# A change to a kernel

A Trainium2 kernel in raw Bass. Each change is traced through the code before it is run; then its result is given, and at the end why.

## The inputs

From the reference program:

~~~python
kernel_name = 'mk_flamingo_gated_d1_seqx_r8_d6c229'
~~~

The reference program's inputs, by name, type and shape:

~~~text
x: float32 [4, 256, 256]
ctx_2048: float32 [4, 256, 256]
g_xattn: float32 [1]
g_ffn: float32 [1]
L0_ffn_gate_w: float32 [8, 256]
L0_ffn_shared_gate_w: float32 [1, 256]
L0_ffn_wg: float32 [8, 176, 256]
L0_ffn_wu: float32 [8, 176, 256]
L0_ffn_wd: float32 [8, 256, 176]
L0_ffn_swg: float32 [704, 256]
L0_ffn_swu: float32 [704, 256]
L0_ffn_swd: float32 [256, 704]
~~~

## The kernel

This version passes the check below. Parts that the changes do not touch are left out, as marked.

~~~python
from contextlib import ExitStack
import concourse.bass as bass
from concourse import mybir
P = 128
B, S, D = 4, 256, 256
T = B * S
TILES = T // P
HALVES = 2
HT = TILES // HALVES
HN = HT * P
HB = B // HALVES
BT = S // P
KC = D // P
E, TOP = 8, 4
EI, SI = 176, 704
ROWS = E * EI + SI
FULL = ROWS // P
LAST = ROWS - FULL * P
UNITS = FULL + 1
MOE = E * EI // P
assert E * EI % P == 0
SHORT = UNITS - MOE - 1
ORDER = [*range(MOE, UNITS), *range(MOE)]
SEGMENTS = [[(e, max(e * EI - c * P, 0), min((e + 1) * EI - c * P, P)) for e in range(E)
             if e * EI < (c + 1) * P and (e + 1) * EI > c * P] for c in range(MOE)]
RING = 12
G = E + 1
GP = G + 1
GU = 2 * KC * P
WC = GU + D
GUL = KC * P
LN_EPS = 1e-5
FP8_MAX, ACT_EPS, W_EPS = 448.0, 1e-4, 1e-6
MAGIC = 2.0 ** 20
EXP_BITS = 0x7F800000
LEAST = 1.5 * 2.0 ** -6
F32, F32R = mybir.dt.float32, mybir.dt.float32r
BF16, I32 = mybir.dt.bfloat16, mybir.dt.int32
ALU = mybir.AluOpType
ACT = mybir.ActivationFunctionType
AX = mybir.AxisListType
def flamingo_gated_block(nc, xs, ctx_t, g_x, g_f, gate_t, w_full, w_last, out_t):
    rows_dram = nc.dram_tensor("rows_dram", (HALVES, G, HN), F32).ap()
    with ExitStack() as stack:
        def sb(name, shape, dt=F32):
            return stack.enter_context(nc.sbuf_tensor(name, shape, dt))
        def sem(name):
            return stack.enter_context(nc.semaphore(name))
        x = sb("x", [P, TILES, D])
        xc = sb("xc", [P, TILES, KC, P])
        xm = sb("xm", [P, TILES, KC, P], BF16)
        xq = sb("xq", [P, TILES, KC, P], BF16)
        xqt = sb("xqt", [P, B, KC, S], BF16)
        cw = sb("cw", [P, B, KC, 2, P])
        cm = sb("cm", [P, B, KC, 2, P], BF16)
        c_exp = sb("c_exp", [P, KC * 2 * P])
        cq = sb("cq", [P, B, KC, 2 * P], BF16)
        y2 = sb("y2", [P, TILES, D])
        x1 = x
        x1t = sb("x1t", [P, KC, T])
        h_hi = sb("h_hi", [P, KC, T], F32R)
        h_lo = sb("h_lo", [P, KC, T], F32R)
# ... lines 63 to 85 left out
        CB = HB * KC * 2
# ... lines 87 to 91 left out
        scl_c = sb("scl_c", [P, HALVES, CB])
# ... lines 93 to 106 left out
        rank = sb("rank", [P, HT, E])
        wsum = sb("wsum", [P, HT, 2])
        comb = sb("comb", [P, HT, G])
        comb_rows = sb("comb_rows", [G, HN])
        eye = sb("eye", [P, P])
        eye_b = sb("eye_b", [P, P], BF16)
        bank = [stack.enter_context(nc.psum_tensor(f"bank{i}", [P, HN], F32)) for i in range(8)]
        GATE = bank[0]
        UP = bank[1:3]
        OUT = bank[3:5]
        P0, P1, P2 = bank[5:8]
        BLK = (P0, P0)
        QT = (GATE, OUT[0])
        ATT = ((UP[0], UP[1]), None, (P0, P2), (P0, P2))
# ... lines 121 to 124 left out
        LOGIT = (P0, P1)
        LOGIT_T = (P2, P0)
        COMBT = (P1, P2)
# ... lines 128 to 138 left out
        factors_filled = sem("factors_filled")
        consts, ident_filled, gate_zeroed = sem("consts"), sem("ident_filled"), sem("gate_zeroed")
        tanh_done, gate_hi_done, gate_split = sem("tanh_done"), sem("gate_hi_done"), sem("gate_split")
        dve_did = sem("dve_did")
        ctx_amax, ctx_amax_t, ctx_blk = sem("ctx_amax"), sem("ctx_amax_t"), sem("ctx_blk")
        ctx_spread, ctx_scales = sem("ctx_spread"), sem("ctx_scales")
        ctx_scaled = sem("ctx_scaled")
        magic_done = sem("magic_done")
        cq_ready = [sem(f"cq_ready{b}") for b in range(B)]
        deq_parts, deq_ready = sem("deq_parts"), sem("deq_ready")
        logits_ready, logits_copied, logits_t = sem("logits_ready"), sem("logits_copied"), sem("logits_t")
        lg_ready, ex_in_ready, ex_ready = sem("lg_ready"), sem("ex_in_ready"), sem("ex_ready")
        comb_done, comb_psum, rows_ready = sem("comb_done"), sem("comb_psum"), sem("rows_ready")
        mean_ready, mean1_ready = sem("mean_ready"), sem("mean1_ready")
        var_ready, root_ready, centred = sem("var_ready"), sem("root_ready"), sem("centred")
        mul_x_ready, x_scaled = sem("mul_x_ready"), sem("x_scaled")
        xq_ready, xqt_psum, xqt_ready = sem("xq_ready"), sem("xqt_psum"), sem("xqt_ready")
# ... lines 156 to 170 left out
        def attended(b):
            return (1, 3, 4, 5)[b]
        def att_view(b, k, jj):
            return ATT1[jj][k][:, 0:D] if b == 1 else ATT[b][k][:, jj * D:(jj + 1) * D]
        def tiles(b):
            return range(BT * b, BT * (b + 1))
        def tile_slice(b):
            return slice(BT * b, BT * (b + 1))
        def qt_view(b):
            return QT[b][:].bitcast(BF16)[:, 0:KC * S].rearrange("p (k t) -> p k t", k=KC)
        def a_slot(n):
            return 2 if n == 2 * UNITS - 1 else n % 2
        def d_of(w, last, n):
            return last[:] if n == 2 * UNITS - 1 else w[:, n % 2, GU:WC]
        def d_hi(n, k):
            return d_of(w_hi, d_hi_last, n)[:, k * P:(k + 1) * P]
        def d_lo(n, k):
            return d_of(w_lo, d_lo_last, n)[:, k * P:(k + 1) * P]
        def number(h, i):
            return UNITS * h + i
        def ups(n):
            return n + 1 - (n // UNITS) - (1 if n % UNITS >= SHORT else 0)
        def mixes(n):
            return MOE * (n // UNITS) + max(0, n % UNITS - SHORT)
        block = stack.enter_context(nc.Block())
        @block.sync
        def _(sp):
            def load_x(b):
                sp.dma_start(x[:, tile_slice(b), :], xs[:, tile_slice(b), :]).then_inc(x_landed[b], 16)
            def load_w(n):
                c, slot = ORDER[n % UNITS], n % RING
                if n >= RING:
                    sp.wait_ge(d_lo_done, n - RING + 1)
                    sp.wait_ge(gu_lo_done, n - RING + 1)
                if c < FULL:
                    sp.dma_start(w_raw[:, slot, :], w_full[c]).then_inc(w_landed[slot], 16)
                else:
                    sp.dma_start(w_raw[:, slot, 0:GUL + D], w_last).then_inc(w_landed[slot], 16)
            def spread_rows(h):
                sp.wait_ge(rows_ready, h + 1)
                sp.dma_start(rows_dram[h], comb_rows[:]).then_inc(rows_stored, 16)
                sp.wait_ge(rows_stored, 16 * (h + 1))
                if h == 1:
                    sp.wait_ge(out_read, 2)
                sp.dma_start(sg_b[:], rows_dram[h, E:G, :].to_broadcast((P, HN))).then_inc(sg_landed, 16)
                for c in range(MOE):
                    if h == 1:
                        sp.wait_ge(mixed_done, c + 1)
                    for e, lo, hi in SEGMENTS[c]:
                        sp.dma_start(mix_b[lo:hi, c, :], rows_dram[h, e:e + 1, :].to_broadcast((hi - lo, HN)))\
                            .then_inc(mix_landed[c], 16)
            def transpose_xq(b):
                sp.wait_ge(xq_ready, b + 1)
                for jj, j in enumerate(tiles(b)):
                    for k in range(KC):
                        sp.dma_start(xqt[:, b, k, jj * P:(jj + 1) * P], xq[:, j, k, :], transpose=True).then_inc(xqt_landed[b - HB], 16)
            for b in range(HB):
                sp.dma_start(x[:, BT * b:BT * b + 1, :], xs[:, BT * b:BT * b + 1, :]).then_inc(x_landed[b], 16)
                sp.dma_start(cw[:, b, 0], ctx_t[:, b, 0]).then_inc(ctx_landed[b], 16)
            sp.wait_ge(gate_zeroed, 1)
            sp.dma_start(gate_raw[:, :, 0:GP], gate_t).then_inc(gate_w_landed, 16)
            sp.dma_start(g_raw[:, 0:1], g_x.to_broadcast((P, 1))).then_inc(gates_landed, 16)
            sp.dma_start(g_raw[:, 1:2], g_f.to_broadcast((P, 1))).then_inc(gates_landed, 16)
            load_w(0)
            load_w(1)
            load_x(2)
            load_x(3)
            for b in (2, 3):
                sp.dma_start(cw[:, b], ctx_t[:, b]).then_inc(ctx_landed[b], 16)
            for n in range(2, RING):
                load_w(n)
# ... lines 242 to 249 left out
            for k in range(KC):
                sp.wait_ge(fin_done, k + 1)
                sp.dma_start(out_t[k, :, 0:HN], fin[:, k, :]).then_inc(stored, 16)
            load_w(RING + UNITS + 1)
            spread_rows(1)
            for n in range(RING + UNITS + 2, 2 * UNITS):
                load_w(n)
            sp.wait_ge(fin_done, KC + 1)
            sp.dma_start(out_t[0, :, HN:T], fin[:, 0, :]).then_inc(stored, 16)
            sp.wait_ge(fin_done, KC + 2)
            sp.dma_start(out_t[1, :, HN:HN + S], fin[:, 1, 0:S]).then_inc(stored, 16)
            sp.wait_ge(stored, 16 * (HALVES * KC + 1))
        @block.gpsimd
        def _(pool):
            nc.gpsimd.memzero(gate_raw[:]).then_inc(gate_zeroed, 1)
            nc.gpsimd.memset(eye[:], 0.0).then_inc(ident_filled, 1)
            nc.gpsimd.memset(factors[:, 0, :], 1.0)
            nc.gpsimd.memset(factors[:, 1, :], (ACT_EPS / FP8_MAX) ** 2)
            nc.gpsimd.memset(halves[:, 0, :], -0.5)
            nc.gpsimd.memset(halves[:, 1, :], 0.5).then_inc(factors_filled, 1)
            pool.wait_ge(ident_filled, 1)
            nc.gpsimd.affine_select(out=eye[:], in_=eye[:], compare_op=ALU.not_equal, fill=1.0, base=0,
                                    pattern=[[-1, P]], channel_multiplier=1).then_inc(ident_filled, 1)
            nc.gpsimd.memset(earlier[:], 0.0).then_inc(ident_filled, 1)
            nc.gpsimd.memset(blk_w[:], 0.0)
            pool.wait_ge(ident_filled, 3)
            nc.gpsimd.affine_select(out=earlier[:], in_=earlier[:], compare_op=ALU.is_ge, fill=1.0, base=0,
                                    pattern=[[-1, E], [1, E]], channel_multiplier=0)
            nc.gpsimd.tensor_copy(eye_b[:], eye[:]).then_inc(consts, 1)
            def roots(b):
                pool.wait_ge(var_ready, b + 1)
                nc.gpsimd.tensor_tensor(root[:, b], ve[:, b], halves[:], ALU.pow).then_inc(root_ready, 1)
            def dequant_parts(h):
                bs = slice(HB * h, HB * (h + 1))
                pool.wait_ge(mul_x_ready, HB * (h + 1))
                nc.gpsimd.tensor_tensor(deq_x[:, bs], safe_x[:, HT * h:HT * (h + 1)].rearrange("p (b j) k -> p b j k", b=HB),
                                        root[:, bs, 0, :].unsqueeze(3).to_broadcast((P, HB, BT, KC)), ALU.mult)
                pool.wait_ge(ctx_scales, h + 1)
                pool.wait_ge(tanh_done, 1)
                nc.gpsimd.tensor_scalar(back_g[:, h, :], safe_c[:, h, :], -1.0 / FP8_MAX, g_tanh[:, 0:1], ALU.mult, ALU.mult)\
                    .then_inc(deq_parts, 1)
            def dequant_scales(h):
                by_batch = (P, HB, BT, 2)
                back = back_g[:, h, :].rearrange("p (b k n) -> p b k n", b=HB, k=KC)
                pool.wait_ge(deq_parts, h + 1)
                for k in range(KC):
                    last = nc.gpsimd.tensor_tensor(
                        deq[:, HT * h:HT * (h + 1), k, :].rearrange("p (b j) n -> p b j n", b=HB),
                        deq_x[:, HB * h:HB * (h + 1), :, k].unsqueeze(3).to_broadcast(by_batch),
                        back[:, :, k, :].unsqueeze(2).to_broadcast(by_batch), ALU.mult)
                last.then_inc(deq_ready, 1)
            def inverse_std1(b):
                pool.wait_ge(var1_ready, b + 1)
                nc.gpsimd.tensor_tensor(rstd1[:, tile_slice(b)], ve1[:, tile_slice(b)], halves[:, 0, :], ALU.pow)\
                    .then_inc(rstd1_ready, 1)
            def residual_sum_0():
                pool.wait_ge(part0_done, 1)
                pool.wait_ge(res0_ready, 1)
                for j in tiles(0):
                    nc.gpsimd.tensor_tensor(x1[:, j, :], x1[:, j, :], y2[:, j, :], ALU.add).then_inc(x1_ready[0], 1)
            def low_gu(n):
                cols = GUL if n % UNITS == SHORT else GU
                pool.wait_ge(gu_hi_done, n + 1)
                nc.gpsimd.tensor_tensor(w_lo[:, n % 2, 0:cols], w_raw[:, n % RING, 0:cols],
                                        w_hi[:, n % 2, 0:cols].bitcast(F32), ALU.subtract).then_inc(gu_lo_done, 1)
            def low_first(which):
                cols = slice(which * KC * P, (which + 1) * KC * P)
                pool.wait_ge(gu_hi_done, 1)
                nc.gpsimd.tensor_tensor(w_lo[:, 0, cols], w_raw[:, 0, cols], w_hi[:, 0, cols].bitcast(F32), ALU.subtract)\
                    .then_inc(gate_lo_done if which == 0 else gu_lo_done, 1)
            def low_d(n):
                at = GUL if n % UNITS == SHORT else GU
                pool.wait_ge(d_hi_done, n + 1)
                nc.gpsimd.tensor_tensor(d_of(w_lo, d_lo_last, n), w_raw[:, n % RING, at:at + D],
                                        d_of(w_hi, d_hi_last, n).bitcast(F32), ALU.subtract).then_inc(d_lo_done, 1)
            def low_gate_w():
                pool.wait_ge(gate_hi_done, 1)
                nc.gpsimd.tensor_tensor(gate_hl[:, :, GP:2 * GP], gate_raw[:, :, 0:GP], gate_hl[:, :, 0:GP].bitcast(F32),
                                        ALU.subtract).then_inc(gate_split, 1)
            def weights(n):
                low_gu(n + 1)
                low_d(n)
            roots(0)
            roots(1)
            dequant_parts(0)
            dequant_scales(0)
            pool.wait_ge(cq_ready[1], 1)
            low_first(0)
            residual_sum_0()
            low_gate_w()
            inverse_std1(0)
            inverse_std1(1)
            pool.wait_ge(y2_ready, 2)
            low_first(1)
            weights(0)
            weights(1)
            weights(2)
# ... lines 347 to 376 left out
        def _(a):
            for b in range(HB):
                a.dma_start(x[:, BT * b + 1:BT * (b + 1), :], xs[:, BT * b + 1:BT * (b + 1), :])\
                    .then_inc(x_second_landed[b], 16)
                a.dma_start(cw[:, b, 1], ctx_t[:, b, 1]).then_inc(ctx_landed[b], 16)
            a.preload_act_table(ACT.Silu)
            def centre(b):
                a.wait_ge(mean_ready, b + 1)
                for j in tiles(b):
                    last = nc.scalar.activation(xc[:, j].rearrange("p k c -> p (k c)"), x[:, j, :], ACT.Identity,
                                                scale=-1.0, bias=mv[:, 0, j, 0:1])
                last.then_inc(centred, 1)
            def scale_ctx(b):
                h, per = b // HB, 2 * KC
                a.wait_ge(ctx_scales, h + 1)
                for i in range(per):
                    at = (b % HB) * per + i
                    last = nc.scalar.activation(cw[:, b, i // 2, i % 2, :], cw[:, b, i // 2, i % 2, :], ACT.Copy,
                                                scale=scl_c[:, h, at:at + 1])
                last.then_inc(ctx_scaled, 1)
            def scale_x(b):
                a.wait_ge(mul_x_ready, b + 1)
                for j in tiles(b):
                    for k in range(KC):
                        last = nc.scalar.activation(xc[:, j, k, :], xc[:, j, k, :], ACT.Copy, scale=mul_x[:, j, k:k + 1])
                last.then_inc(x_scaled, 1)
            def magic_x(b):
                a.wait_ge(x_scaled, b + 1)
                nc.scalar.activation(xm[:, tile_slice(b)], xc[:, tile_slice(b)], ACT.Abs, scale=MAGIC).then_inc(magic_done, 1)
            def magic_ctx(b):
                a.wait_ge(ctx_scaled, b + 1)
                nc.scalar.activation(cm[:, b], cw[:, b], ACT.Abs, scale=MAGIC).then_inc(magic_done, 1)
            def copy_xqt(b):
                a.wait_ge(xqt_psum, b + 1)
                nc.scalar.activation(xqt[:, b], qt_view(b), ACT.Copy).then_inc(xqt_ready, 1)
            def residual0(b):
                a.wait_ge(deq_ready, b // HB + 1)
                for jj, j in enumerate(tiles(b)):
                    a.wait_ge(att_ready, attended(b) - (1 if b == 1 and jj == 0 else 0))
                    for n in range(2):
                        ns = slice(n * P, (n + 1) * P)
                        last = nc.scalar.activation(y2[:, j, ns], att_view(b, 0, jj)[:, ns], ACT.Copy, scale=deq[:, j, 0, n:n + 1])
                last.then_inc(res0_ready, 1)
            def copy_x1t(b):
                a.wait_ge(x1t_psum, KC * (b + 1))
                nc.scalar.activation(x1t[:, :, b * S:(b + 1) * S], X1T[b][:].rearrange("p (k t) -> p k t", k=KC), ACT.Copy)\
                    .then_inc(x1t_copied, 1)
            def high_h(b):
                a.wait_ge(y2t_psum, KC * (b + 1))
                nc.scalar.activation(h_hi[:, :, b * S:(b + 1) * S], Y2T[b][:].rearrange("p (k t) -> p k t", k=KC), ACT.Copy)\
                    .then_inc(h_hi_done, 1)
            def high_h_by_blocks(b):
                ts = slice(b * S, (b + 1) * S)
                for k, done in enumerate((h_hi_first, h_hi_done)):
                    a.wait_ge(y2t_psum, KC * b + k + 1)
                    nc.scalar.activation(h_hi[:, k, ts], Y2T1[k][:, 0:S], ACT.Copy).then_inc(done, 1)
            def high_gate_w():
                a.wait_ge(gate_w_landed, 16)
                nc.scalar.activation(gate_hl[:], gate_raw[:], ACT.Copy).then_inc(gate_hi_done, 1)
            def copy_logits(h):
                a.wait_ge(logits_ready, h + 1)
                nc.scalar.activation(lg_rows[:], LOGIT[h][:], ACT.Copy).then_inc(logits_copied, 1)
            def exp_router(h):
                a.wait_ge(ex_in_ready, h + 1)
                nc.scalar.activation(ex[:], ex_in[:], ACT.Exp).then_inc(ex_ready, 1)
            def copy_comb(h):
                a.wait_ge(comb_psum, h + 1)
                if h == 1:
                    a.wait_ge(rows_stored, 16)
                nc.scalar.activation(comb_rows[:], COMBT[h][0:G, :], ACT.Copy).then_inc(rows_ready, 1)
            def high_gu(n):
                cols = GUL if n % UNITS == SHORT else GU
                a.wait_ge(w_landed[n % RING], 16 * (n // RING + 1))
                if n >= 2:
                    if (n - 2) % UNITS == SHORT:
                        a.wait_ge(gate_done, n - 1)
                    else:
                        a.wait_ge(up_done, ups(n - 2))
                nc.scalar.activation(w_hi[:, n % 2, 0:cols], w_raw[:, n % RING, 0:cols], ACT.Copy).then_inc(gu_hi_done, 1)
            def high_d(n):
                at = GUL if n % UNITS == SHORT else GU
                nc.scalar.activation(d_of(w_hi, d_hi_last, n), w_raw[:, n % RING, at:at + D], ACT.Copy)\
                    .then_inc(d_hi_done, 1)
            def silu_unit(n):
                i = n % UNITS
                a.wait_ge(gate_done, n + 1)
                if i < SHORT:
                    nc.scalar.activation(silu[:, n % 2, :], GATE[:], ACT.Silu).then_inc(silu_done, 1)
                elif i == SHORT:
                    nc.scalar.activation(silu[0:LAST, n % 2, :], UP[n % 2][0:LAST, :], ACT.Silu).then_inc(silu_done, 1)
                else:
                    nc.scalar.activation(GATE[:], GATE[:], ACT.Silu).then_inc(silu_done, 1)
            def high_a(n):
                rows = LAST if n % UNITS == SHORT else P
                a.wait_ge(act_done, n + 1)
                nc.scalar.activation(a_hi[0:rows, a_slot(n), :], UP[n % 2][0:rows, :], ACT.Copy).then_inc(a_hi_done, 1)
            def front(n):
                if n + 1 < 2 * UNITS:
                    high_gu(n + 1)
            def middle(n):
                silu_unit(n)
                high_d(n)
            def unit(n):
                front(n)
                middle(n)
                high_a(n)
            centre(0)
            scale_x(0)
            centre(1)
            a.wait_ge(gates_landed, 32)
            nc.scalar.activation(g_tanh[:], g_raw[:], ACT.Tanh).then_inc(tanh_done, 1)
            magic_x(0)
            scale_ctx(0)
            scale_x(1)
            magic_x(1)
            copy_xqt(0)
            scale_ctx(1)
            magic_ctx(1)
            high_gu(0)
            copy_xqt(1)
            residual0(0)
            high_gate_w()
            residual0(1)
            high_d(0)
            high_gu(1)
            copy_x1t(0)
            copy_x1t(1)
            high_h(0)
            high_h_by_blocks(1)
            copy_logits(0)
# ... lines 507 to 593 left out
        def _(v):
            steps = [0]
            def did(ins):
                steps[0] += 1
                ins.then_inc(dve_did, 1)
                return steps[0]
            def after(step):
                v.wait_ge(dve_did, step)
            def max_ctx(b):
                v.wait_ge(ctx_landed[b], 32 if b < HB else 16)
                per = 2 * KC
                nc.vector.tensor_reduce(amax_c[:, b // HB, (b % HB) * per:(b % HB + 1) * per],
                                        cw[:, b].rearrange("p k n c -> p (k n) c"),
                                        op=ALU.max, axis=AX.X, apply_absolute_value=True).then_inc(ctx_amax, 1)
            def moments(which, src, b, done, step=None):
                if step is None:
                    for j in tiles(b):
                        last = nc.vector.bn_stats(bn[:, which, j, :], src[:, j, :])
                    step = did(last)
                after(step)
                for j in tiles(b):
                    last = nc.vector.bn_aggr(mv[:, which, j, :], bn[:, which, j, :])
                last.then_inc(done, 1)
            def sums_x(j, landed):
                v.wait_ge(landed, 16)
                return did(nc.vector.bn_stats(bn[:, 0, j, :], x[:, j, :]))
            def stats_x(b, step=None):
                if step is None:
                    v.wait_ge(x_landed[b], 16)
                moments(0, x, b, mean_ready, step)
                v.wait_ge(mean_ready, b + 1)
                nc.vector.scalar_tensor_tensor(ve[:, b], mv[:, 0, tile_slice(b), 1].unsqueeze(1).to_broadcast((P, 2, BT)), LN_EPS,
                                               factors[:], ALU.add, ALU.mult).then_inc(var_ready, 1)
            def block_max_ctx(h):
                v.wait_ge(ctx_amax_t, h + 1)
                largest = nc.vector.tensor_reduce(blk_c[:, h:h + 1], BLK[h][0:CB, 0:P], op=ALU.max, axis=AX.X)
                if h == 0:
                    largest.then_inc(ctx_blk, 1)
                    return
                after(did(largest))
                nc.vector.tensor_copy(blk_w[0:CB, :], blk_c[:, h:h + 1].to_broadcast((CB, P))).then_inc(ctx_blk, 1)
            def scales_ctx(h):
                v.wait_ge(ctx_spread, h + 1)
                safe = did(nc.vector.tensor_scalar(safe_c[:, h, :], BLK[h][:, P:P + CB], W_EPS, None, ALU.max))
                after(safe)
                after(did(nc.vector.reciprocal(scl_c[:, h, :], safe_c[:, h, :])))
                nc.vector.tensor_scalar(scl_c[:, h, :], scl_c[:, h, :], FP8_MAX, None, ALU.mult).then_inc(ctx_scales, 1)
            def flat(t):
                return t.rearrange("p a b c -> p (a b c)")
            def views_x(b):
                js = tile_slice(b)
                return flat(xc[:, js]), flat(xm[:, js]), flat(xq[:, js])
            def views_ctx(b):
                return flat(cw[:, b]), flat(cm[:, b]), cq[:, b].rearrange("p k c -> p (k c)")
            def power_of_two_ctx0():
                v.wait_ge(ctx_scaled, 1)
                val, mag, _ = views_ctx(0)
                after(did(nc.vector.tensor_scalar(c_exp[:].bitcast(I32), val.bitcast(I32), EXP_BITS, None, ALU.bitwise_and)))
                after(did(nc.vector.tensor_scalar(mag, c_exp[:], 1.5 * MAGIC, LEAST * MAGIC, ALU.mult, ALU.max)))
            def rounded(views, magics, done):
                val, mag, out = views
                v.wait_ge(magic_done, magics)
                after(did(nc.vector.scalar_tensor_tensor(val, mag, LEAST * MAGIC, val, ALU.max, ALU.add)))
                nc.vector.scalar_tensor_tensor(out, mag, LEAST * MAGIC, val, ALU.max, ALU.subtract).then_inc(done, 1)
            def max_x(b):
                v.wait_ge(centred, b + 1)
                return did(nc.vector.tensor_reduce(amax_x[:, tile_slice(b), :], xc[:, tile_slice(b)],
                                                   op=ALU.max, axis=AX.X, apply_absolute_value=True))
            def scales_x(b, amax_step):
                js = tile_slice(b)
                v.wait_ge(root_ready, b + 1)
                after(amax_step)
                after(did(nc.vector.scalar_tensor_tensor(safe_x[:, js], amax_x[:, js], 1.0 / FP8_MAX,
                                                         root[:, b, 1, :].unsqueeze(2).to_broadcast((P, BT, KC)),
                                                         ALU.mult, ALU.max)))
                nc.vector.reciprocal(mul_x[:, js], safe_x[:, js]).then_inc(mul_x_ready, 1)
            def residual1(b):
                v.wait_ge(deq_ready, b // HB + 1)
                for jj, j in enumerate(tiles(b)):
                    v.wait_ge(att_ready, attended(b) - (1 if b == 1 and jj == 0 else 0))
                    for n in range(2):
                        ns = slice(n * P, (n + 1) * P)
                        last = nc.vector.scalar_tensor_tensor(x1[:, j, ns], att_view(b, 1, jj)[:, ns],
                                                              deq[:, j, 1, n:n + 1], x[:, j, ns], ALU.mult, ALU.add)
                if b == 0:
                    last.then_inc(part0_done, 1)
                    return None
                return did(last)
            def residual_sum(b, step):
                after(step)
                v.wait_ge(res0_ready, b + 1)
                nc.vector.tensor_tensor(x1[:, tile_slice(b), :], x1[:, tile_slice(b), :], y2[:, tile_slice(b), :], ALU.add)\
                    .then_inc(x1_ready[b], 1)
            def stats_x1(b):
                if b == 0:
                    for jj, j in enumerate(tiles(0)):
                        v.wait_ge(x1_ready[0], jj + 1)
                        step = did(nc.vector.bn_stats(bn[:, 1, j, :], x1[:, j, :]))
                else:
                    v.wait_ge(x1_ready[b], 1)
                    step = None
                moments(1, x1, b, mean1_ready, step)
                v.wait_ge(mean1_ready, b + 1)
                nc.vector.tensor_scalar(ve1[:, tile_slice(b)], mv[:, 1, tile_slice(b), 1], LN_EPS, None, ALU.add)\
                    .then_inc(var1_ready, 1)
            def norm_x1(b):
                v.wait_ge(rstd1_ready, b + 1)
                for j in tiles(b):
                    last = nc.vector.tensor_scalar(y2[:, j, :], x1[:, j, :], mv[:, 1, j, 0:1], rstd1[:, j:j + 1],
                                                   ALU.subtract, ALU.mult)
                    if b == 1 and j < BT * b + 1:
                        last.then_inc(y2_first, 1)
                last.then_inc(y2_ready, 1)
            def low_h(b):
                ts = slice(b * S, (b + 1) * S)
                v.wait_ge(h_hi_done, b + 1)
                nc.vector.tensor_tensor(h_lo[:, :, ts], Y2T[b][:].rearrange("p (k t) -> p k t", k=KC),
                                        h_hi[:, :, ts].bitcast(F32), ALU.subtract).then_inc(h_lo_done, 1)
            def low_h_by_blocks(b):
                ts = slice(b * S, (b + 1) * S)
                v.wait_ge(h_hi_first, 1)
                nc.vector.tensor_tensor(h_lo[:, 0, ts], Y2T1[0][:, 0:S], h_hi[:, 0, ts].bitcast(F32), ALU.subtract)
                v.wait_ge(h_hi_done, b + 1)
                nc.vector.tensor_tensor(h_lo[:, 1, ts], Y2T1[1][:, 0:S], h_hi[:, 1, ts].bitcast(F32), ALU.subtract)\
                    .then_inc(h_lo_done, 1)
# ... lines 719 to 734 left out
            def route_rank(equal):
                after(equal)
                after(did(nc.vector.tensor_tensor(eq[:], eq[:], earlier[:].unsqueeze(1).to_broadcast((P, HT, E, E)), ALU.mult)))
                after(did(nc.vector.tensor_tensor(gt[:], gt[:], eq[:], ALU.add)))
                return did(nc.vector.tensor_reduce(rank[:], gt[:], op=ALU.add, axis=AX.X))
            def route_weigh(h, ranked):
                after(ranked)
                v.wait_ge(ex_ready, h + 1)
                if h == 1:
                    v.wait_ge(comb_psum, h)
                chosen = did(nc.vector.scalar_tensor_tensor(comb[:, :, 0:E], rank[:], TOP - 0.5, ex[:, :, 0:E], ALU.is_lt, ALU.mult))
                nc.vector.tensor_scalar(wsum[:, :, 1], ex[:, :, E], 1.0, None, ALU.add)
                after(chosen)
                after(did(nc.vector.tensor_reduce(wsum[:, :, 0:1], comb[:, :, 0:E], op=ALU.add, axis=AX.X)))
                after(did(nc.vector.reciprocal(wsum[:], wsum[:])))
                nc.vector.tensor_tensor(comb[:, :, 0:E], comb[:, :, 0:E], wsum[:, :, 0:1].to_broadcast((P, HT, E)), ALU.mult)
                nc.vector.tensor_copy(comb[:, :, E:G], wsum[:, :, 1:2]).then_inc(comb_done, 1)
            def mixed(n):
                c = ORDER[n % UNITS]
                v.wait_ge(silu_done, n + 1)
                v.wait_ge(mix_landed[c], 16 * len(SEGMENTS[c]) * (n // UNITS + 1))
                nc.vector.tensor_tensor(silu[:, n % 2, :], GATE[:], mix_b[:, c, :], ALU.mult).then_inc(mixed_done, 1)
# ... lines 757 to 768 left out
            def low_a(n):
                v.wait_ge(a_hi_done, n + 1)
                if n % UNITS == SHORT:
                    nc.vector.tensor_tensor(a_hi[LAST:2 * LAST, n % 2, :], UP[n % 2][0:LAST, :],
                                            a_hi[0:LAST, n % 2, :].bitcast(F32), ALU.subtract).then_inc(a_lo_done, 1)
                else:
                    nc.vector.tensor_tensor(a_lo[:, a_slot(n), :], UP[n % 2][:], a_hi[:, a_slot(n), :].bitcast(F32),
                                            ALU.subtract).then_inc(a_lo_done, 1)
            def acts(n):
                if n % UNITS > SHORT:
                    mixed(n)
                gated(n)
            def unit(n):
                acts(n)
                low_a(n)
            def weigh_shared(h):
                v.wait_ge(sg_landed, 16 * (h + 1))
                if h == 1:
                    v.wait_ge(stored, 16 * KC)
                for k in range(KC):
                    v.wait_ge(out_done, 2 * KC * h + k + 1)
                    nc.vector.tensor_tensor(fin[:, k, :], OUT[k][:], sg_b[:], ALU.mult).then_inc(out_read, 1)
            def add_shared(h, k):
                v.wait_ge(out_read, KC * h + k + 1)
                xt = x1t[:, k, h * HN:(h + 1) * HN]
                return did(nc.vector.scalar_tensor_tensor(xt, fin[:, k, :], g_tanh[:, 1:2], xt, ALU.mult, ALU.add))
# ... lines 795 to 806 left out
            def finish(h, added):
                for k in range(KC):
                    after(added[k])
                    v.wait_ge(out_done, 2 * KC * h + KC + k + 1)
                    nc.vector.scalar_tensor_tensor(fin[:, k, :], OUT[k][:], g_tanh[:, 1:2], x1t[:, k, h * HN:(h + 1) * HN],
                                                   ALU.mult, ALU.add).then_inc(fin_done, 1)
            sums_x(1, x_second_landed[0])
            sums_0 = sums_x(0, x_landed[0])
# ... lines 815 to 821 left out
            max_ctx(1)
            v.wait_ge(consts, 1)
            block_max_ctx(0)
            max_1 = max_x(1)
            scales_ctx(0)
            scales_x(1, max_1)
            rounded(views_x(0), 1, xq_ready)
            power_of_two_ctx0()
            rounded(views_ctx(0), 1, cq_ready[0])
            rounded(views_x(1), 2, xq_ready)
            rounded(views_ctx(1), 3, cq_ready[1])
            residual1(0)
            part_1 = residual1(1)
            stats_x1(0)
            residual_sum(1, part_1)
            stats_x1(1)
            norm_x1(0)
# ... lines 839 to 864 left out
            acts(6)
            weigh_shared(0)
            low_a(6)
            acts(7)
            low_a(7)
            acts(8)
            rounded(views_ctx(2), 4, cq_ready[2])
            low_a(8)
            acts(9)
            rounded(views_x(2), 5, xq_ready)
            low_a(9)
            acts(10)
            rounded(views_x(3), 6, xq_ready)
            low_a(10)
            acts(11)
            rounded(views_ctx(3), 7, cq_ready[3])
            low_a(11)
            acts(12)
            part_2 = residual1(2)
            low_a(12)
            residual_sum(2, part_2)
            stats_x1(2)
# ... lines 887 to 928 left out
        def _(pe):
            def ctx_block_max(h):
                pe.wait_ge(ctx_amax, HB * (h + 1))
                if h == 0:
                    pe.wait_ge(consts, 1)
                else:
                    pe.wait_ge(logits_copied, 1)
                nc.tensor.transpose(BLK[h][0:CB, 0:P], amax_c[:, h, :], eye[:]).then_inc(ctx_amax_t, 1)
            def ctx_spread_max(h):
                pe.wait_ge(ctx_blk, h + 1)
                if h == 0:
                    nc.tensor.matmul(BLK[h][:, P:P + CB], blk_c[:, h:h + 1].to_broadcast((CB, P)), eye[0:CB, 0:CB],
                                     start=True, stop=True).then_inc(ctx_spread, 1)
                else:
                    nc.tensor.matmul(BLK[h][:, P:P + CB], blk_w[:], eye[:, 0:CB], start=True, stop=True).then_inc(ctx_spread, 1)
            def transpose_xq(b):
                pe.wait_ge(xq_ready, b + 1)
                view = qt_view(b)
                for jj, j in enumerate(tiles(b)):
                    for k in range(KC):
                        last = nc.tensor.transpose(view[:, k, jj * P:(jj + 1) * P], xq[:, j, k, :], eye_b[:])
                last.then_inc(xqt_psum, 1)
            def attend(b):
                if b < HB:
                    pe.wait_ge(xqt_ready, b + 1)
                else:
                    pe.wait_ge(xqt_landed[b - HB], 16 * BT * KC)
                pe.wait_ge(cq_ready[b], 1)
                if b == 2:
                    pe.wait_ge(ctx_scales, 2)
                    pe.wait_ge(lg_ready, 1)
                if b == 3:
                    pe.wait_ge(x1_ready[2], 1)
                for k in range(KC):
                    for jj in range(BT):
                        last = nc.tensor.matmul(att_view(b, k, jj), xqt[:, b, k, jj * P:(jj + 1) * P],
                                                cq[:, b, k, :], start=True, stop=True)
                last.then_inc(att_ready, 1)
            def attend_by_tiles(b):
                pe.wait_ge(xqt_ready, b + 1)
                pe.wait_ge(cq_ready[b], 1)
                for jj in range(BT):
                    for k in range(KC):
                        last = nc.tensor.matmul(att_view(b, k, jj), xqt[:, b, k, jj * P:(jj + 1) * P],
                                                cq[:, b, k, :], start=True, stop=True)
                    last.then_inc(att_ready, 1)
            def transpose_tokens(b, src, dst, done):
                for k in range(KC):
                    for jj, j in enumerate(tiles(b)):
                        last = nc.tensor.transpose(dst[b][:, k * S + jj * P:k * S + (jj + 1) * P], src[:, j, k * P:(k + 1) * P], eye[:])
                    last.then_inc(done, 1)
            def transpose_x1(b):
                pe.wait_ge(x1_ready[b], BT if b == 0 else 1)
                transpose_tokens(b, x1, X1T, x1t_psum)
            def transpose_y2(b):
                pe.wait_ge(y2_ready, b + 1)
                if b == 2:
                    pe.wait_ge(x1t_copied, 3)
                transpose_tokens(b, y2, Y2T, y2t_psum)
            def transpose_y2_by_blocks(b):
                pe.wait_ge(y2_first, 1)
                for jj, j in enumerate(tiles(b)):
                    if jj == 1:
                        pe.wait_ge(y2_ready, b + 1)
                    for k in range(KC):
                        done = nc.tensor.transpose(Y2T1[k][:, jj * P:(jj + 1) * P], y2[:, j, k * P:(k + 1) * P], eye[:])
                        if jj == 1:
                            done.then_inc(y2t_psum, 1)
            def three_passes(out, w, x_of, start, stop):
                blocks = len(w)
                for k in range(blocks):
                    for i, (a, b) in enumerate(((0, 0), (0, 1), (1, 0))):
                        last = nc.tensor.matmul(out, w[k][a], x_of[k][b], start=(start and k == 0 and i == 0),
                                                stop=(stop and k == blocks - 1 and i == 2))
                return last
            def tokens(h):
                ts = slice(h * HN, (h + 1) * HN)
                return [(h_hi[:, k, ts], h_lo[:, k, ts]) for k in range(KC)]
            def w_gu(n, which):
                at = which * KC * P
                return [(w_hi[:, n % 2, at + k * P:at + (k + 1) * P], w_lo[:, n % 2, at + k * P:at + (k + 1) * P])
                        for k in range(KC)]
            def router(h):
                pe.wait_ge(h_hi_done, HB * (h + 1))
                pe.wait_ge(h_lo_done, HB * h + 1)
                ts = slice(h * HN, (h + 1) * HN)
                for k in range(KC):
                    nc.tensor.matmul(LOGIT[h][:], gate_hl[:, k, :], h_hi[:, k, ts], start=(k == 0), stop=False)
                pe.wait_ge(h_lo_done, HB * (h + 1))
                for k in range(KC):
                    last = nc.tensor.matmul(LOGIT[h][:], gate_hl[:, k, :], h_lo[:, k, ts], start=False, stop=(k == KC - 1))
                last.then_inc(logits_ready, 1)
# ... lines 1021 to 1040 left out
            def transpose_logits(h):
                pe.wait_ge(logits_copied, h + 1)
                if h == 1:
                    pe.wait_ge(x1t_copied, 4)
                for jj in range(HT):
                    last = nc.tensor.transpose(LOGIT_T[h][:, jj * P:(jj + 1) * P], lg_rows[:, jj * P:(jj + 1) * P], eye[:])
                last.then_inc(logits_t, 1)
            def transpose_comb(h):
                pe.wait_ge(comb_done, h + 1)
                for jj in range(HT):
                    last = nc.tensor.transpose(COMBT[h][0:G, jj * P:(jj + 1) * P], comb[:, jj, :], eye[:])
                last.then_inc(comb_psum, 1)
            def keep_clock_up(count):
                for _ in range(count):
                    nc.tensor.matmul(GATE[:], eye_b[:], xqt[:, 0].rearrange("p k t -> p (k t)"), start=True, stop=True)
# ... lines 1056 to 1069 left out
            def up(n):
                if n % UNITS == SHORT:
                    return
                if n >= 2:
                    pe.wait_ge(a_lo_done, n - 1)
                three_passes(UP[n % 2][:], w_gu(n, 1), tokens(n // UNITS), True, True).then_inc(up_done, 1)
            def down(n):
                h, i = n // UNITS, n % UNITS
                start, stop = i in (0, SHORT + 1), i in (SHORT, UNITS - 1)
                pe.wait_ge(d_lo_done, n + 1)
                if start:
                    if i == 0 and h == 1:
                        pe.wait_ge(fin_done, KC)
                    if i == SHORT + 1:
                        pe.wait_ge(out_read, KC * (h + 1))
                if i == SHORT:
                    pe.wait_ge(a_lo_done, n + 1)
                    for k in range(KC):
                        nc.tensor.matmul(OUT[k][:], d_hi(n, k), a_hi[:, a_slot(n), :], start=start, stop=False)
                        nc.tensor.matmul(OUT[k][:], d_lo(n, k), a_hi[:, a_slot(n), :], start=False, stop=stop)\
                            .then_inc(out_done, 1)
                    return
                pe.wait_ge(a_hi_done, n + 1)
                nc.tensor.matmul(OUT[0][:], d_hi(n, 0), a_hi[:, a_slot(n), :], start=start, stop=False)
                nc.tensor.matmul(OUT[0][:], d_lo(n, 0), a_hi[:, a_slot(n), :], start=False, stop=False)
                nc.tensor.matmul(OUT[1][:], d_hi(n, 1), a_hi[:, a_slot(n), :], start=start, stop=False)
                pe.wait_ge(a_lo_done, n + 1)
                done = nc.tensor.matmul(OUT[0][:], d_hi(n, 0), a_lo[:, a_slot(n), :], start=False, stop=stop)
                if stop:
                    done.then_inc(out_done, 1)
                nc.tensor.matmul(OUT[1][:], d_lo(n, 1), a_hi[:, a_slot(n), :], start=False, stop=False)
                done = nc.tensor.matmul(OUT[1][:], d_hi(n, 1), a_lo[:, a_slot(n), :], start=False, stop=stop)
                if stop:
                    done.then_inc(out_done, 1)
            def down_block(n, k, stop=False):
                pe.wait_ge(d_lo_done, n + 1)
                pe.wait_ge(a_hi_done, n + 1)
                nc.tensor.matmul(OUT[k][:], d_hi(n, k), a_hi[:, a_slot(n), :], start=False, stop=False)
                nc.tensor.matmul(OUT[k][:], d_lo(n, k), a_hi[:, a_slot(n), :], start=False, stop=False)
                pe.wait_ge(a_lo_done, n + 1)
                done = nc.tensor.matmul(OUT[k][:], d_hi(n, k), a_lo[:, a_slot(n), :], start=False, stop=stop)
                if stop:
                    done.then_inc(out_done, 1)
            def unit(n):
                gate(n)
                up(n)
                down(n - 1)
            ctx_block_max(0)
            ctx_spread_max(0)
            transpose_xq(0)
            attend(0)
            transpose_xq(1)
            keep_clock_up(2)
            attend_by_tiles(1)
            keep_clock_up(9)
            transpose_x1(0)
            keep_clock_up(4)
            transpose_x1(1)
# ... lines 1128 to 1135 left out
            transpose_logits(0)
            three_passes(UP[0][:], w[1:], tokens(0)[1:], False, True).then_inc(up_done, 1)
            unit(1)
            unit(2)
# ... lines 1140 to 1194 left out
def kernel(**inputs):
# ... lines 1196 to 1206 left out
    def cols(w, chunks, rows):
        return w.reshape(chunks, rows, KC, P).transpose(0, 3, 2, 1).reshape(chunks, P, KC * rows)
# ... lines 1209 to 1217 left out
    args = [nc.dram_tensor(n, v.shape, mybir.dt.from_np(v.dtype), kind="ExternalInput").ap() for n, v in arrays.items()]
    out_t = nc.dram_tensor("out_t", (KC, P, T), F32, kind="ExternalOutput").ap()
# ... lines 1220 to 1224 left out
~~~

## The check

Each version is built for the chip and then run in the instruction-level simulator with its race detector on. The run must end, and the outputs must be finite and agree with the reference within bounds. A version can fail by a data race, a semaphore race, a deadlock, NaN or inf, wrong values, a read of memory that it has not written, or a refusal by the build. The simulator fills memory that was never written with NaN and refuses most reads of bytes that still belong to an earlier tile. The race detector takes semaphore waits and drains, with what follows from them, as order. Queue order serves between TensorE's matmuls and transposes, except in the row-tile case below; on another engine it does not order a compute instruction's write after an earlier compute instruction's read, whatever the distance. It also counts as data races, when nothing orders them, two engines on one PSUM bank and 32-partition quadrant, reads included; two matmuls from different row tiles of one tiling mode into one bank and quadrant; and two Pool instructions in which different Q7 cores both read or both write the same 16 partitions, the cores being counted from each operand's start partition. A wait on an engine's compute instruction covers its earlier compute instructions. Most reads of SBUF or PSUM bytes last written under another tensor's name are refused, padding included.

## Change 1, to the kernel above

~~~diff
--- before.py
+++ after.py
@@ -32,7 +32,6 @@
 LN_EPS = 1e-5
 FP8_MAX, ACT_EPS, W_EPS = 448.0, 1e-4, 1e-6
 MAGIC = 2.0 ** 20
-EXP_BITS = 0x7F800000
 LEAST = 1.5 * 2.0 ** -6
 F32, F32R = mybir.dt.float32, mybir.dt.float32r
 BF16, I32 = mybir.dt.bfloat16, mybir.dt.int32
@@ -53,7 +52,6 @@
         xqt = sb("xqt", [P, B, KC, S], BF16)
         cw = sb("cw", [P, B, KC, 2, P])
         cm = sb("cm", [P, B, KC, 2, P], BF16)
-        c_exp = sb("c_exp", [P, KC * 2 * P])
         cq = sb("cq", [P, B, KC, 2 * P], BF16)
         y2 = sb("y2", [P, TILES, D])
         x1 = x
@@ -110,6 +108,7 @@
         comb_rows = sb("comb_rows", [G, HN])
         eye = sb("eye", [P, P])
         eye_b = sb("eye_b", [P, P], BF16)
+        minus_eye = sb("minus_eye", [P, P])
         bank = [stack.enter_context(nc.psum_tensor(f"bank{i}", [P, HN], F32)) for i in range(8)]
         GATE = bank[0]
         UP = bank[1:3]
@@ -142,8 +141,8 @@
         dve_did = sem("dve_did")
         ctx_amax, ctx_amax_t, ctx_blk = sem("ctx_amax"), sem("ctx_amax_t"), sem("ctx_blk")
         ctx_spread, ctx_scales = sem("ctx_spread"), sem("ctx_scales")
-        ctx_scaled = sem("ctx_scaled")
-        magic_done = sem("magic_done")
+        ctx_scaled = [sem(f"ctx_scaled{b}") for b in range(B)]
+        magic_done, clamped, x_summed = sem("magic_done"), sem("clamped"), sem("x_summed")
         cq_ready = [sem(f"cq_ready{b}") for b in range(B)]
         deq_parts, deq_ready = sem("deq_parts"), sem("deq_ready")
         logits_ready, logits_copied, logits_t = sem("logits_ready"), sem("logits_copied"), sem("logits_t")
@@ -176,8 +175,6 @@
             return range(BT * b, BT * (b + 1))
         def tile_slice(b):
             return slice(BT * b, BT * (b + 1))
-        def qt_view(b):
-            return QT[b][:].bitcast(BF16)[:, 0:KC * S].rearrange("p (k t) -> p k t", k=KC)
         def a_slot(n):
             return 2 if n == 2 * UNITS - 1 else n % 2
         def d_of(w, last, n):
@@ -220,7 +217,7 @@
                         sp.dma_start(mix_b[lo:hi, c, :], rows_dram[h, e:e + 1, :].to_broadcast((hi - lo, HN)))\
                             .then_inc(mix_landed[c], 16)
             def transpose_xq(b):
-                sp.wait_ge(xq_ready, b + 1)
+                sp.wait_ge(xq_ready, b - HB + 1)
                 for jj, j in enumerate(tiles(b)):
                     for k in range(KC):
                         sp.dma_start(xqt[:, b, k, jj * P:(jj + 1) * P], xq[:, j, k, :], transpose=True).then_inc(xqt_landed[b - HB], 16)
@@ -275,7 +272,8 @@
             pool.wait_ge(ident_filled, 3)
             nc.gpsimd.affine_select(out=earlier[:], in_=earlier[:], compare_op=ALU.is_ge, fill=1.0, base=0,
                                     pattern=[[-1, E], [1, E]], channel_multiplier=0)
-            nc.gpsimd.tensor_copy(eye_b[:], eye[:]).then_inc(consts, 1)
+            nc.gpsimd.tensor_copy(eye_b[:], eye[:])
+            nc.gpsimd.tensor_scalar(minus_eye[:], eye[:], -1.0, None, ALU.mult).then_inc(consts, 1)
             def roots(b):
                 pool.wait_ge(var_ready, b + 1)
                 nc.gpsimd.tensor_tensor(root[:, b], ve[:, b], halves[:], ALU.pow).then_inc(root_ready, 1)
@@ -333,10 +331,9 @@
             roots(1)
             dequant_parts(0)
             dequant_scales(0)
-            pool.wait_ge(cq_ready[1], 1)
-            low_first(0)
             residual_sum_0()
             low_gate_w()
+            low_first(0)
             inverse_std1(0)
             inverse_std1(1)
             pool.wait_ge(y2_ready, 2)
@@ -393,7 +390,7 @@
                     at = (b % HB) * per + i
                     last = nc.scalar.activation(cw[:, b, i // 2, i % 2, :], cw[:, b, i // 2, i % 2, :], ACT.Copy,
                                                 scale=scl_c[:, h, at:at + 1])
-                last.then_inc(ctx_scaled, 1)
+                last.then_inc(ctx_scaled[b], 1)
             def scale_x(b):
                 a.wait_ge(mul_x_ready, b + 1)
                 for j in tiles(b):
@@ -404,11 +401,11 @@
                 a.wait_ge(x_scaled, b + 1)
                 nc.scalar.activation(xm[:, tile_slice(b)], xc[:, tile_slice(b)], ACT.Abs, scale=MAGIC).then_inc(magic_done, 1)
             def magic_ctx(b):
-                a.wait_ge(ctx_scaled, b + 1)
+                a.wait_ge(ctx_scaled[b], 1)
                 nc.scalar.activation(cm[:, b], cw[:, b], ACT.Abs, scale=MAGIC).then_inc(magic_done, 1)
             def copy_xqt(b):
                 a.wait_ge(xqt_psum, b + 1)
-                nc.scalar.activation(xqt[:, b], qt_view(b), ACT.Copy).then_inc(xqt_ready, 1)
+                nc.scalar.activation(xqt[:, b], QT[b][:].rearrange("p (k t) -> p k t", k=KC), ACT.Copy).then_inc(xqt_ready, 1)
             def residual0(b):
                 a.wait_ge(deq_ready, b // HB + 1)
                 for jj, j in enumerate(tiles(b)):
@@ -487,16 +484,16 @@
             nc.scalar.activation(g_tanh[:], g_raw[:], ACT.Tanh).then_inc(tanh_done, 1)
             magic_x(0)
             scale_ctx(0)
+            magic_ctx(0)
             scale_x(1)
             magic_x(1)
             copy_xqt(0)
-            scale_ctx(1)
             magic_ctx(1)
-            high_gu(0)
+            residual0(0)
             copy_xqt(1)
-            residual0(0)
             high_gate_w()
             residual0(1)
+            high_gu(0)
             high_d(0)
             high_gu(1)
             copy_x1t(0)
@@ -645,16 +642,24 @@
                 return flat(xc[:, js]), flat(xm[:, js]), flat(xq[:, js])
             def views_ctx(b):
                 return flat(cw[:, b]), flat(cm[:, b]), cq[:, b].rearrange("p k c -> p (k c)")
-            def power_of_two_ctx0():
-                v.wait_ge(ctx_scaled, 1)
-                val, mag, _ = views_ctx(0)
-                after(did(nc.vector.tensor_scalar(c_exp[:].bitcast(I32), val.bitcast(I32), EXP_BITS, None, ALU.bitwise_and)))
-                after(did(nc.vector.tensor_scalar(mag, c_exp[:], 1.5 * MAGIC, LEAST * MAGIC, ALU.mult, ALU.max)))
             def rounded(views, magics, done):
                 val, mag, out = views
                 v.wait_ge(magic_done, magics)
                 after(did(nc.vector.scalar_tensor_tensor(val, mag, LEAST * MAGIC, val, ALU.max, ALU.add)))
                 nc.vector.scalar_tensor_tensor(out, mag, LEAST * MAGIC, val, ALU.max, ALU.subtract).then_inc(done, 1)
+            def sum_with_magic_x(b, magics):
+                val, mag, _ = views_x(b)
+                v.wait_ge(magic_done, magics)
+                least = nc.vector.tensor_scalar(mag, mag, LEAST * MAGIC, None, ALU.max)
+                least.then_inc(clamped, 1)
+                v.wait_ge(clamped, b + 1)
+                nc.vector.tensor_tensor(val, val, mag, ALU.add).then_inc(x_summed, 1)
+            def scale_ctx1():
+                v.wait_ge(ctx_scales, 1)
+                for i in range(2 * KC):
+                    last = nc.vector.tensor_scalar(cw[:, 1, i // 2, i % 2, :], cw[:, 1, i // 2, i % 2, :],
+                                                   scl_c[:, 0, 2 * KC + i:2 * KC + i + 1], None, ALU.mult)
+                last.then_inc(ctx_scaled[1], 1)
             def max_x(b):
                 v.wait_ge(centred, b + 1)
                 return did(nc.vector.tensor_reduce(amax_x[:, tile_slice(b), :], xc[:, tile_slice(b)],
@@ -825,11 +830,11 @@
             max_1 = max_x(1)
             scales_ctx(0)
             scales_x(1, max_1)
-            rounded(views_x(0), 1, xq_ready)
-            power_of_two_ctx0()
-            rounded(views_ctx(0), 1, cq_ready[0])
-            rounded(views_x(1), 2, xq_ready)
-            rounded(views_ctx(1), 3, cq_ready[1])
+            sum_with_magic_x(0, 1)
+            scale_ctx1()
+            rounded(views_ctx(0), 2, cq_ready[0])
+            sum_with_magic_x(1, 3)
+            rounded(views_ctx(1), 4, cq_ready[1])
             residual1(0)
             part_1 = residual1(1)
             stats_x1(0)
@@ -868,16 +873,16 @@
             acts(7)
             low_a(7)
             acts(8)
-            rounded(views_ctx(2), 4, cq_ready[2])
+            rounded(views_ctx(2), 5, cq_ready[2])
             low_a(8)
             acts(9)
-            rounded(views_x(2), 5, xq_ready)
+            rounded(views_x(2), 6, xq_ready)
             low_a(9)
             acts(10)
-            rounded(views_x(3), 6, xq_ready)
+            rounded(views_x(3), 7, xq_ready)
             low_a(10)
             acts(11)
-            rounded(views_ctx(3), 7, cq_ready[3])
+            rounded(views_ctx(3), 8, cq_ready[3])
             low_a(11)
             acts(12)
             part_2 = residual1(2)
@@ -941,12 +946,14 @@
                                      start=True, stop=True).then_inc(ctx_spread, 1)
                 else:
                     nc.tensor.matmul(BLK[h][:, P:P + CB], blk_w[:], eye[:, 0:CB], start=True, stop=True).then_inc(ctx_spread, 1)
-            def transpose_xq(b):
-                pe.wait_ge(xq_ready, b + 1)
-                view = qt_view(b)
+            def transpose_less_sums(b):
+                pe.wait_ge(clamped, b + 1)
+                pe.wait_ge(x_summed, b + 1)
                 for jj, j in enumerate(tiles(b)):
                     for k in range(KC):
-                        last = nc.tensor.transpose(view[:, k, jj * P:(jj + 1) * P], xq[:, j, k, :], eye_b[:])
+                        out = QT[b][:, k * S + jj * P:k * S + (jj + 1) * P]
+                        nc.tensor.matmul(out, xc[:, j, k, :], minus_eye[:], start=True, stop=False)
+                        last = nc.tensor.matmul(out, xm[:, j, k, :], eye_b[:], start=False, stop=True)
                 last.then_inc(xqt_psum, 1)
             def attend(b):
                 if b < HB:
@@ -1116,9 +1123,9 @@
                 down(n - 1)
             ctx_block_max(0)
             ctx_spread_max(0)
-            transpose_xq(0)
+            transpose_less_sums(0)
             attend(0)
-            transpose_xq(1)
+            transpose_less_sums(1)
             keep_clock_up(2)
             attend_by_tiles(1)
             keep_clock_up(9)
~~~

### Trace

1. The hunks, in order.
 - `EXP_BITS` and `c_exp` go (2,048 B per partition). `minus_eye` [P, P] F32 comes (512 B).
 - `ctx_scaled` becomes one semaphore per batch. `clamped` and `x_summed` are new.
 - `qt_view` goes, and `copy_xqt` reads `QT[b]` as a full F32 bank.
 - SP `transpose_xq` waits on `xq_ready` at `b - HB + 1`.
 - Pool builds `minus_eye` before `consts`, drops the wait on `cq_ready[1]`, and runs `low_first(0)` after `low_gate_w()`.
 - ScalarE gains `magic_ctx(0)`, loses `scale_ctx(1)`, and runs `residual0(0)` before `copy_xqt(1)` and `high_gu(0)` after `residual0(1)`.
 - VectorE replaces `rounded` for x of batches 0 and 1 with `sum_with_magic_x`, gains `scale_ctx1`, loses `power_of_two_ctx0`, and its magic counts move up.
 - PE replaces `transpose_xq` with `transpose_less_sums`.

2. Space: SBUF use falls by 1,536 B. The printed functions hold no other use of `c_exp`, `EXP_BITS` or `qt_view`. Semaphores grow by five.

3. `minus_eye`: who writes `eye` before it is read? The `memset` and `affine_select` bring `ident_filled` to 2, the `memset` of `earlier` to 3, and Pool waits for 3. `eye` is therefore complete for both the copy and the `tensor_scalar`. Both start at partition 0, so each core keeps its own 16 partitions, and the operands are in SBUF, which is legal for GpSimd. `consts` now sits on the later instruction, and a wait on it covers the `eye_b` copy and the `earlier` select. PE waits for `consts` in `ctx_block_max(0)`, ahead of the first use of `minus_eye`.

4. Magic counts. ScalarE issues `magic_x(0)`, `magic_ctx(0)`, `magic_x(1)`, `magic_ctx(1)`, giving 1, 2, 3, 4, all from one strict FIFO engine. VectorE waits for 1 (x0), 2 (ctx0), 3 (x1), 4 (ctx1). The later four waits were 4 to 7 and are now 5 to 8, matching the one extra increment; the later ScalarE calls are left out and unaltered.

5. `ctx_scaled`: batch 0 is incremented by ScalarE `scale_ctx(0)`, batch 1 by VectorE `scale_ctx1`. Each semaphore has one incrementer and `magic_ctx(b)` waits for 1 on its own. With a single counter, two engines could have met the wait in either order; the list rules that out. Batches 2 and 3 go through the same printed `scale_ctx`.

6. `scale_ctx1` overwrites `cw[:, 1]` in place. Is the earlier read by `max_ctx(1)`, on the same VectorE, ordered? `v.wait_ge(ctx_scales, 1)` waits on the last instruction of `scales_ctx(0)`, issued after `max_ctx(1)`, and that wait covers earlier instructions. It also covers the write of `scl_c`, read as a pointer scalar; columns `2 * KC + i` run 4 to 7, batch 1's half. Both DMA halves were awaited by 32 in `max_ctx(1)`. Afterwards ScalarE reads through `ctx_scaled[1]`, and `rounded(views_ctx(1), 4, ...)` overwrites only after `magic_done` is 4.

7. `cm[:, 0]` was written by VectorE and is now written by ScalarE `magic_ctx(0)`, which waits for its own `scale_ctx(0)`. `rounded(views_ctx(0), 2, ...)` starts after `magic_done` 2, so the read of `cw` is over before the in-place add.

8. `sum_with_magic_x(b)`: the clamp writes `xm` in place after ScalarE's increment; `clamped >= b + 1` separates it from the add; the add writes `xc` in place after ScalarE's `Abs` has read it. For b = 0 the counts are 1, for b = 1 they are 2. PE waits for both before reading. The printed lines write no more to `xc` or `xm` of tiles 0 to 3.

9. Values in `transpose_less_sums`. `matmul` gives lhsT.T @ rhs, so the first product is -(x + mag) with features on partitions, and the second adds mag. Is the sign still that of the old `xq`? The old result was mag - (x + mag), so it is. The clamp `LEAST * MAGIC` = 1.5 * 2^14 is exact in bf16. Each instruction pairs equal dtypes: F32 with F32, bf16 with bf16. The F32 operands are not F32R, products with -1 and zeros lose nothing, and the difference is an exact coarse value that bf16 then holds.

10. Accumulation in one bank: four groups write columns [0,128), [256,384), [128,256), [384,512). Does a later `start=True` spoil an earlier group? The Trainium skill's PSUM page says the flag clears written-bits over the whole bank and leaves data; each group's second matmul precedes the next start, so no open group loses its bits. 512 fp32 fill the 2 KiB bank exactly.

11. Bank use: `QT[0]` is GATE. `keep_clock_up(2)` rewrites GATE after `attend(0)` has waited for `xqt_ready` 1, hence after `copy_xqt(0)` read it. `QT[1]` is OUT[0]. `ATT1` is defined in left-out lines, but `attend_by_tiles(1)` waits for `xqt_ready` 2, after OUT[0] was read. The moved `residual0(0)` reads UP[0] while PE writes OUT[0], a different bank. Whole-bank use instead of half creates no new overlap.

12. `xq_ready`: only `rounded(views_x(2), 6, ...)` and `rounded(views_x(3), 7, ...)` increment it, to 1 and 2. SP waits 1 for b = 2 and 2 for b = 3. The count closes.

13. Can the reorder deadlock?
 - PE `transpose_less_sums(0)` needs `x_summed` 1, which needs only `magic_x(0)`.
 - VectorE then runs `scale_ctx1`, releasing `magic_ctx(1)`.
 - `attend(0)` needs `cq_ready[0]` (magic 2) and `copy_xqt(0)`, both ahead of `residual0(0)`.
 - `residual0(0)` needs `deq_ready` 1, whose Pool inputs are `mul_x_ready` 2, `ctx_scales` 1 and `tanh_done`, all earlier.
 - `copy_xqt(1)` needs `x_summed` 2, from magic 3, already issued.
 - `residual0(1)` needs `attend_by_tiles(1)`, which needs `xqt_ready` 2 and `cq_ready[1]` (magic 4), both earlier.

14. Pool after the reorder: `residual_sum_0` needs `part0_done` and `res0_ready` 1; `low_gate_w` needs `high_gate_w`; `low_first(0)` needs `high_gu(0)`, after `residual0(1)`. None of these waits for `low_first(0)`. The first consumer of `gate_lo_done` is in left-out `first_products`, called after the x1 transposes, whose inputs do not pass through `low_first(0)`. The dropped `cq_ready[1]` wait protected no bytes `low_first` touches: `w_lo` is fresh, and `w_raw` and `w_hi` come through `gu_hi_done`. `x1` is ordered by `part0_done`.

15. Weighing: no fault found. The riskiest new access is PE's read of the in-place `xc` and `xm`, closed by `pe.wait_ge(x_summed, b + 1)`; next is the cross-engine scaling of `cw[:, 1]`, closed by `ctx_scaled[1]`. A remaining doubt is an unseen user of a renumbered semaphore. The forecast is that the version passes.

Verdict before the run: it passes the check (chance of passing: 87 in 100).

### Result

The version passed the check.

## Why change 1 passed

A near version failed with a semaphore race:

~~~text
SemaphoreRace: Activation (I-442) waits for semaphore $153 ctx_scaled >= 1, which can be met by Activation (I-440) (incremented it to 1) and also by DVE (I-879) (incremented it to 2): on hardware the wait may pass after either.
~~~

From that version to this one:

~~~diff
--- before.py
+++ after.py
@@ -142,5 +142,5 @@
         ctx_amax, ctx_amax_t, ctx_blk = sem("ctx_amax"), sem("ctx_amax_t"), sem("ctx_blk")
         ctx_spread, ctx_scales = sem("ctx_spread"), sem("ctx_scales")
-        ctx_scaled = sem("ctx_scaled")
+        ctx_scaled = [sem(f"ctx_scaled{b}") for b in range(B)]
         magic_done, clamped, x_summed = sem("magic_done"), sem("clamped"), sem("x_summed")
         cq_ready = [sem(f"cq_ready{b}") for b in range(B)]
@@ -218,5 +218,5 @@
                             .then_inc(mix_landed[c], 16)
             def transpose_xq(b):
-                sp.wait_ge(xq_ready, b + 1)
+                sp.wait_ge(xq_ready, b - HB + 1)
                 for jj, j in enumerate(tiles(b)):
                     for k in range(KC):
@@ -391,5 +391,5 @@
                     last = nc.scalar.activation(cw[:, b, i // 2, i % 2, :], cw[:, b, i // 2, i % 2, :], ACT.Copy,
                                                 scale=scl_c[:, h, at:at + 1])
-                last.then_inc(ctx_scaled, 1)
+                last.then_inc(ctx_scaled[b], 1)
             def scale_x(b):
                 a.wait_ge(mul_x_ready, b + 1)
@@ -402,5 +402,5 @@
                 nc.scalar.activation(xm[:, tile_slice(b)], xc[:, tile_slice(b)], ACT.Abs, scale=MAGIC).then_inc(magic_done, 1)
             def magic_ctx(b):
-                a.wait_ge(ctx_scaled, b + 1)
+                a.wait_ge(ctx_scaled[b], 1)
                 nc.scalar.activation(cm[:, b], cw[:, b], ACT.Abs, scale=MAGIC).then_inc(magic_done, 1)
             def copy_xqt(b):
@@ -660,5 +660,5 @@
                     last = nc.vector.tensor_scalar(cw[:, 1, i // 2, i % 2, :], cw[:, 1, i // 2, i % 2, :],
                                                    scl_c[:, 0, 2 * KC + i:2 * KC + i + 1], None, ALU.mult)
-                last.then_inc(ctx_scaled, 1)
+                last.then_inc(ctx_scaled[1], 1)
             def max_x(b):
                 v.wait_ge(centred, b + 1)
~~~

The easiest place to break was the count that releases `magic_ctx`, because the change moves the scaling of context batch 1 to VectorE (`scale_ctx1`) while batch 0 stays on ScalarE (`scale_ctx(0)`). Each function's own wait is for `ctx_scales` 1, and no wait orders one against the other.

The near version used one counter for both, with `last.then_inc(ctx_scaled, 1)` on each engine and `a.wait_ge(ctx_scaled, b + 1)`. Its message names Activation I-442 waiting for `ctx_scaled >= 1`, which Activation I-440 or DVE I-879 can meet. I-442 is likely `magic_ctx(0)`, I-440 the last activation of `scale_ctx(0)` and I-879 the last `tensor_scalar` of `scale_ctx1`. If VectorE came first, `magic_ctx(0)` could read `cw[:, 0]` before its scaling had landed.

Here `ctx_scaled = [sem(f"ctx_scaled{b}") for b in range(B)]` gives each batch its own counter, and `a.wait_ge(ctx_scaled[b], 1)` for batches 0 and 1 can be met only by that batch's producer. The deciding rule, that one wait must not be open to different unordered increments, is in the message; the check only lists a semaphore race as a failure. The diff's other hunk, SP's wait on `xq_ready`, has no part in the message. The old kernel did all printed scaling on ScalarE, one queue, so its single counter was sound.

On a chip. No chip run of this version is shown, and a pass in the simulator leaves that open.

The trace in hindsight. The forecast was right. Step 5 decided it: one incrementer per semaphore, and it foresaw the near version's failure.

A step is false. Step 13 says `x_summed` 1 "needs only `magic_x(0)`". `sum_with_magic_x(0, 1)` also waits for `clamped`, and it is issued behind `scales_x(1, max_1)`, which waits for `root_ready` 2 from Pool's `roots(1)`. That chain is issued earlier and closes no cycle, so the finding stands.

Steps 4, 5, 11 and 14 rested partly on left-out lines (later ScalarE calls, `ATT1`, `first_products`). Step 9 rested on its "lose nothing" for fp32 products. The pass settles these for the simulator, step 9's only to within the check's bounds, and with them step 15's doubt about an unseen user.

To carry over. When a change moves one producer of a shared counting semaphore to another engine, check whether an earlier wait on that counter can now be met by either engine's increment, and whether each producer has its own semaphore or an order.
